# PSUM ring waits ahead of the inverse-transform matmuls in the frequency-mixing stage

A Trainium2 kernel in raw Bass, reviewed for correctness before it was run.

## The reference

~~~python
import numpy as np
import jax
import jax.numpy as jnp
def _softmax(x, axis=-1):
    return jax.nn.softmax(x, axis=axis)
def _gelu(x):
    return jax.nn.gelu(x, approximate=True)
def _silu(x):
    return jax.nn.silu(x)
def _sigmoid(x):
    return jax.nn.sigmoid(x)
def _layernorm(x, axis=-1, eps=1e-05):
    m = jnp.mean(x, axis=axis, keepdims=True)
    v = jnp.var(x, axis=axis, keepdims=True)
    return (x - m) / jnp.sqrt(v + eps)
def _scatter_add(tgt, idx, src, axis=0):
    return tgt.at[idx].add(src)
def _segment_sum(src, seg, n):
    return jax.ops.segment_sum(src, seg, n)
kernel_name = 'mk_metaformer_d1_conv_nchw128_r2_22f4ad'
def setup_inputs(seed: int=0):
    np.random.seed(seed)
    _w = jnp.asarray
    def _rec_inputs():
        import jax
        import jax.numpy as jnp
        _gk = jax.random.key(seed)
        x = -0.0002091 + 1 * jax.random.normal(jax.random.fold_in(_gk, 1), (32, 64, 56, 56), jnp.float32)
        return x
    x = _rec_inputs()
    def _L0_conv_setup():
        import jax, jax.numpy as jnp
        import numpy as np
        BN_EPS = 1e-05
        def binary_activation(x):
            out_fwd = jnp.sign(x)
            m1 = (x < -1.0).astype(x.dtype)
            m2 = (x < 0.0).astype(x.dtype)
            m3 = (x < 1.0).astype(x.dtype)
            out1 = -1.0 * m1 + (x * x + 2.0 * x) * (1.0 - m1)
            out2 = out1 * m2 + (-x * x + 2.0 * x) * (1.0 - m2)
            out3 = out2 * m3 + 1.0 * (1.0 - m3)
            return jax.lax.stop_gradient(out_fwd - out3) + out3
        def binary_conv3x3(x, w, stride=1):
            scale = jax.lax.stop_gradient(jnp.mean(jnp.abs(w), axis=(1, 2, 3), keepdims=True))
            bw_no_grad = jax.lax.stop_gradient(scale * jnp.sign(w))
            cw = jnp.clip(w, -1.0, 1.0)
            bw = bw_no_grad - jax.lax.stop_gradient(cw) + cw
            return jax.lax.conv_general_dilated(x, bw, window_strides=(stride, stride), padding=[(1, 1), (1, 1)], dimension_numbers=('NCHW', 'OIHW', 'NCHW'))
        def batchnorm_inference(y, gamma, beta, mean, var):
            inv = gamma * jax.lax.rsqrt(var + BN_EPS)
            return y * inv[None, :, None, None] + (beta - mean * inv)[None, :, None, None]
        key = jax.random.key(seed)
        k1, k2, k3 = jax.random.split(key, 3)
        N, Cin, Cout, H, W = (32, 64, 64, 56, 56)
        x = jax.random.normal(k1, (N, Cin, H, W), dtype=jnp.float32)
        weight = jax.random.normal(k2, (Cout, Cin, 3, 3), dtype=jnp.float32) * 0.1
        gamma = jnp.ones((Cout,), dtype=jnp.float32)
        beta = jnp.zeros((Cout,), dtype=jnp.float32)
        bn_mean = jnp.zeros((Cout,), dtype=jnp.float32)
        bn_var = jax.random.uniform(k3, (Cout,), dtype=jnp.float32)
        return {'x': x, 'weight': weight, 'gamma': gamma, 'beta': beta, 'bn_mean': bn_mean, 'bn_var': bn_var}
    _L0_conv_all = _L0_conv_setup()
    _L0_conv_in = {k: v for k, v in _L0_conv_all.items() if k in ('weight', 'gamma', 'beta', 'bn_mean', 'bn_var')}
    del _L0_conv_all
    def _L0_ffn_setup():
        import jax, jax.numpy as jnp
        import numpy as np
        PADDED_SL = 4096
        TEMPERATURE = 1.0
        SIGMA_POW = 0.25
        def _stu_conv(phi, u, n):
            b, sl, d = u.shape
            sgn = jnp.where(jnp.arange(sl) % 2 == 0, 1.0, -1.0).astype(u.dtype)
            sgn3 = sgn[None, :, None]
            Vf = jnp.fft.rfft(phi, n=n, axis=0)
            Uf_p = jnp.fft.rfft(u, n=n, axis=1)
            Uf_m = jnp.fft.rfft(u * sgn3, n=n, axis=1)
            U_plus = jnp.fft.irfft(Vf[None, :, :, None] * Uf_p[:, :, None, :], n=n, axis=1)[:, :sl]
            U_minus = jnp.fft.irfft(Vf[None, :, :, None] * Uf_m[:, :, None, :], n=n, axis=1)[:, :sl]
            U_minus = U_minus * sgn[None, :, None, None]
            return (U_plus, U_minus)
        def _compute_spectral(u, sigma, phi, Mpp, Mpm):
            U_plus, U_minus = _stu_conv(phi, u, PADDED_SL)
            s = sigma ** SIGMA_POW
            out = jnp.einsum('btkd,k,kde->bte', U_plus, s, Mpp)
            out = out + jnp.einsum('btkd,k,kde->bte', U_minus, s, Mpm)
            return out
        def _compute_ar_u(Mu, u):
            sl = u.shape[1]
            out = jnp.zeros(u.shape[:2] + (Mu.shape[-1],), dtype=u.dtype)
            for i in range(Mu.shape[0]):
                ui = jnp.pad(u, ((0, 0), (i, 0), (0, 0)))[:, :sl]
                out = out + jnp.einsum('btd,de->bte', ui, Mu[i])
            return out
        def _stu(u, sigma, phi, Mu, Mpp, Mpm):
            return _compute_spectral(u, sigma, phi, Mpp, Mpm) + _compute_ar_u(Mu, u)
        key = jax.random.key(seed)
        ks = jax.random.split(key, 8)
        b, sl, d, K, k_u = (2, 2048, 64, 16, 3)
        x = jax.random.normal(ks[0], (b, sl, d), dtype=jnp.float32)
        sigma = jax.random.uniform(ks[1], (K,), dtype=jnp.float32, minval=0.001, maxval=1.0)
        phi = jax.random.normal(ks[2], (sl, K), dtype=jnp.float32) / np.sqrt(sl)
        M_u = jax.random.normal(ks[3], (4, k_u, d, d), dtype=jnp.float32) * 0.02
        M_phi_plus = jax.random.normal(ks[4], (4, K, d, d), dtype=jnp.float32) * 0.02
        M_phi_minus = jax.random.normal(ks[5], (4, K, d, d), dtype=jnp.float32) * 0.02
        log_weights = jnp.ones((4,), dtype=jnp.float32)
        u01 = jax.random.uniform(ks[6], (4,), dtype=jnp.float32, minval=1e-06, maxval=1.0 - 1e-06)
        gumbel = -jnp.log(-jnp.log(u01))
        return {'x': x, 'sigma': sigma, 'phi': phi, 'M_u': M_u, 'M_phi_plus': M_phi_plus, 'M_phi_minus': M_phi_minus, 'log_weights': log_weights, 'gumbel': gumbel}
    _L0_ffn_all = _L0_ffn_setup()
    _L0_ffn_in = {k: v for k, v in _L0_ffn_all.items() if k in ('sigma', 'phi', 'M_u', 'M_phi_plus', 'M_phi_minus', 'log_weights', 'gumbel')}
    del _L0_ffn_all
    return {'x': x, 'L0_conv_weight': _L0_conv_in['weight'], 'L0_conv_gamma': _L0_conv_in['gamma'], 'L0_conv_beta': _L0_conv_in['beta'], 'L0_conv_bn_mean': _L0_conv_in['bn_mean'], 'L0_conv_bn_var': _L0_conv_in['bn_var'], 'L0_ffn_sigma': _L0_ffn_in['sigma'], 'L0_ffn_phi': _L0_ffn_in['phi'], 'L0_ffn_M_u': _L0_ffn_in['M_u'], 'L0_ffn_M_phi_plus': _L0_ffn_in['M_phi_plus'], 'L0_ffn_M_phi_minus': _L0_ffn_in['M_phi_minus'], 'L0_ffn_log_weights': _L0_ffn_in['log_weights'], 'L0_ffn_gumbel': _L0_ffn_in['gumbel']}
def reference(x, L0_conv_weight, L0_conv_gamma, L0_conv_beta, L0_conv_bn_mean, L0_conv_bn_var, L0_ffn_sigma, L0_ffn_phi, L0_ffn_M_u, L0_ffn_M_phi_plus, L0_ffn_M_phi_minus, L0_ffn_log_weights, L0_ffn_gumbel):
    import jax
    import jax.numpy as jnp
    def _L0_conv_ref(x, weight, gamma, beta, bn_mean, bn_var):
        import jax, jax.numpy as jnp
        import numpy as np
        BN_EPS = 1e-05
        def binary_activation(x):
            out_fwd = jnp.sign(x)
            m1 = (x < -1.0).astype(x.dtype)
            m2 = (x < 0.0).astype(x.dtype)
            m3 = (x < 1.0).astype(x.dtype)
            out1 = -1.0 * m1 + (x * x + 2.0 * x) * (1.0 - m1)
            out2 = out1 * m2 + (-x * x + 2.0 * x) * (1.0 - m2)
            out3 = out2 * m3 + 1.0 * (1.0 - m3)
            return jax.lax.stop_gradient(out_fwd - out3) + out3
        def binary_conv3x3(x, w, stride=1):
            scale = jax.lax.stop_gradient(jnp.mean(jnp.abs(w), axis=(1, 2, 3), keepdims=True))
            bw_no_grad = jax.lax.stop_gradient(scale * jnp.sign(w))
            cw = jnp.clip(w, -1.0, 1.0)
            bw = bw_no_grad - jax.lax.stop_gradient(cw) + cw
            return jax.lax.conv_general_dilated(x, bw, window_strides=(stride, stride), padding=[(1, 1), (1, 1)], dimension_numbers=('NCHW', 'OIHW', 'NCHW'))
        def batchnorm_inference(y, gamma, beta, mean, var):
            inv = gamma * jax.lax.rsqrt(var + BN_EPS)
            return y * inv[None, :, None, None] + (beta - mean * inv)[None, :, None, None]
        residual = x
        out = binary_activation(x)
        out = binary_conv3x3(out, weight, stride=1)
        out = batchnorm_inference(out, gamma, beta, bn_mean, bn_var)
        return out + residual
    def _L0_ffn_ref(x, sigma, phi, M_u, M_phi_plus, M_phi_minus, log_weights, gumbel):
        import jax, jax.numpy as jnp
        import numpy as np
        PADDED_SL = 4096
        TEMPERATURE = 1.0
        SIGMA_POW = 0.25
        def _stu_conv(phi, u, n):
            b, sl, d = u.shape
            sgn = jnp.where(jnp.arange(sl) % 2 == 0, 1.0, -1.0).astype(u.dtype)
            sgn3 = sgn[None, :, None]
            Vf = jnp.fft.rfft(phi, n=n, axis=0)
            Uf_p = jnp.fft.rfft(u, n=n, axis=1)
            Uf_m = jnp.fft.rfft(u * sgn3, n=n, axis=1)
            U_plus = jnp.fft.irfft(Vf[None, :, :, None] * Uf_p[:, :, None, :], n=n, axis=1)[:, :sl]
            U_minus = jnp.fft.irfft(Vf[None, :, :, None] * Uf_m[:, :, None, :], n=n, axis=1)[:, :sl]
            U_minus = U_minus * sgn[None, :, None, None]
            return (U_plus, U_minus)
        def _compute_spectral(u, sigma, phi, Mpp, Mpm):
            U_plus, U_minus = _stu_conv(phi, u, PADDED_SL)
            s = sigma ** SIGMA_POW
            out = jnp.einsum('btkd,k,kde->bte', U_plus, s, Mpp)
            out = out + jnp.einsum('btkd,k,kde->bte', U_minus, s, Mpm)
            return out
        def _compute_ar_u(Mu, u):
            sl = u.shape[1]
            out = jnp.zeros(u.shape[:2] + (Mu.shape[-1],), dtype=u.dtype)
            for i in range(Mu.shape[0]):
                ui = jnp.pad(u, ((0, 0), (i, 0), (0, 0)))[:, :sl]
                out = out + jnp.einsum('btd,de->bte', ui, Mu[i])
            return out
        def _stu(u, sigma, phi, Mu, Mpp, Mpm):
            return _compute_spectral(u, sigma, phi, Mpp, Mpm) + _compute_ar_u(Mu, u)
        T = x.shape[1]
        outs = []
        for i, frac in enumerate((1, 2, 4, 8)):
            xi = x[:, :T // frac]
            si = _stu(xi, sigma, phi, M_u[i], M_phi_plus[i], M_phi_minus[i])
            si = jnp.pad(si, ((0, 0), (0, T - si.shape[1]), (0, 0)))
            outs.append(si)
        y_soft = jax.nn.softmax((log_weights + gumbel) / TEMPERATURE)
        y_hard = jax.nn.one_hot(jnp.argmax(y_soft), 4, dtype=y_soft.dtype)
        weights = y_hard - jax.lax.stop_gradient(y_soft) + y_soft
        stacked = jnp.stack(outs, axis=-1)
        return jnp.sum(stacked * weights, axis=-1)
    def _gn(v, G=32, eps=1e-05):
        B_, C_, H_, W_ = v.shape
        g = v.reshape(B_, G, C_ // G, H_, W_)
        m = jnp.mean(g, axis=(2, 3, 4), keepdims=True)
        s = jnp.var(g, axis=(2, 3, 4), keepdims=True)
        return ((g - m) / jnp.sqrt(s + eps)).reshape(v.shape)
    def _ln_c(v, eps=1e-06):
        m = jnp.mean(v, axis=1, keepdims=True)
        s = jnp.var(v, axis=1, keepdims=True)
        return (v - m) / jnp.sqrt(s + eps)
    def _ln_t(v, eps=1e-05):
        m = jnp.mean(v, axis=-1, keepdims=True)
        s = jnp.var(v, axis=-1, keepdims=True)
        return (v - m) / jnp.sqrt(s + eps)
    def _to_tokens(v):
        B_, C_, H_, W_ = v.shape
        return v.reshape(B_, C_, H_ * W_).transpose(0, 2, 1)
    def _from_tokens(t, like):
        B_, C_, H_, W_ = like.shape
        return t.transpose(0, 2, 1).reshape(B_, C_, H_, W_)
    x = x + _L0_conv_ref(_ln_c(x), L0_conv_weight, L0_conv_gamma, L0_conv_beta, L0_conv_bn_mean, L0_conv_bn_var)
    t = _to_tokens(x)
    t = t + _L0_ffn_ref(_ln_t(t), L0_ffn_sigma, L0_ffn_phi, L0_ffn_M_u, L0_ffn_M_phi_plus, L0_ffn_M_phi_minus, L0_ffn_log_weights, L0_ffn_gumbel)
    x = _from_tokens(t, x)
    return x
_drawn_inputs = setup_inputs
def setup_inputs(seed=0):
    import zlib
    import numpy as np
    out = dict(_drawn_inputs(seed))
    spreads = {'L0_conv_gamma': (1.0, 0.2),
     'L0_conv_beta': (0.0, 0.309),
     'L0_conv_bn_mean': (0.0, 0.1),
     'L0_ffn_log_weights': (1.0, 0.2)}
    factors = {}
    for name, (base, spread) in spreads.items():
        noise = np.random.default_rng([zlib.crc32(name.encode()), seed]).standard_normal(out[name].shape)
        drawn = base * np.exp(spread * noise) if base else spread * noise
        out[name] = jnp.asarray(drawn.astype(out[name].dtype))
    for name, factor in factors.items():
        out[name] = (out[name] * factor).astype(out[name].dtype)
    return out
~~~

## The kernel before

This version passed the check below.

Parts that the change does not touch are left out, as marked.

~~~python
from contextlib import ExitStack
import numpy as np
import concourse.bass as bass
from concourse import mybir
F32 = mybir.dt.float32
BF16 = mybir.dt.bfloat16
F16 = mybir.dt.float16
I32 = mybir.dt.int32
ALU = mybir.AluOpType
ACT = mybir.ActivationFunctionType
AX = mybir.AxisListType.X
NIMG, CH, HGT, WID = 32, 64, 56, 56
TOK = HGT * WID
NBR = 4
KF, KU = 16, 3
PHI_LEN = 2048
NFFT = 4096
NA = 32
NB = TOK // NA
NSLOT = 64
NALPHA = 32
NROW = 2 * NSLOT
NUNIT = NSLOT // 2
NF = 2 * NALPHA
NK = 2 * KF + KU
KI = 64
KROWS = KI + NK
KS = 3 * NK
NPAIR = NIMG // 2
PREFETCHED = (0, 1, NPAIR - 2, NPAIR - 1)
ZCOLS = NIMG * CH + KS
CROWS = 8
NCONV = HGT // CROWS
CW = CROWS * WID
ACH = 4
NTOK = NA // ACH
HALF = NTOK // 2
TW = ACH * 2 * CH
MASKG = 8
NMASK = NA // MASKG
ROWS_A = (NBR - 1) * NK
ROWS_B = NK
M_COLS = CH * CH
M_PIECES = ((0, 0, ROWS_A, 0), (1, 0, ROWS_B, ROWS_A), (1, KI, ROWS_B, ROWS_A))
HALF_TOP = 14
EXPONENT = 0x7F800000
RSQRT_MAGIC = 0x5F3759DF
NEWTON = 3
# ... lines 49 to 52 left out
def constants():
# ... lines 54 to 97 left out
    eye = np.tile(np.eye(NK), (NBR, 1))
    select = np.tile(eye, (1, 3))
# ... lines 100 to 125 left out
RSQRT_STEPS = 2 + 3 * NEWTON
REFINE_STEPS = 4 * NEWTON
# ... lines 128 to 141 left out
def prepare(nc, d, keep):
    with ExitStack() as own:
        def sb(name, shape, dt=F32):
            return own.enter_context(nc.sbuf_tensor(name, shape, dt))
        def sem(name):
            return own.enter_context(nc.semaphore(name))
# ... lines 148 to 164 left out
        p_w = own.enter_context(nc.psum_tensor("p_w", [128, 4, 512], F32))
        p_f = own.enter_context(nc.psum_tensor("p_f", [128, 4, 512], F32))
# ... lines 167 to 317 left out
def norm_and_convolve(nc, d, keep):
    with ExitStack() as own:
        def sb(name, shape, dt=F32):
            return own.enter_context(nc.sbuf_tensor(name, shape, dt))
        def sem(name):
            return own.enter_context(nc.semaphore(name))
# ... lines 324 to 335 left out
        p_cen = own.enter_context(nc.psum_tensor("p_cen", [128, 2, 512], F32))
        p_conv = own.enter_context(nc.psum_tensor("p_conv", [128, 2, 512], F32))
        p_xt = own.enter_context(nc.psum_tensor("p_xt", [128, 2, 512], F32))
        p_rt = own.enter_context(nc.psum_tensor("p_rt", [128, 2, 512], F32))
# ... lines 340 to 535 left out
        def _(dve):
            STEPS = 1 + RSQRT_STEPS + 2 + 2
# ... lines 538 to 613 left out
                                            st2[:, 0, 32 * h:32 * h + 32].unsqueeze(2).to_broadcast([NB, 32, CH]),
                                            ALU.subtract).then_inc(done, 1)
                assert n[0] == STEPS, n[0]
            dve.wait_ge(keep["m_loaded"], 16 * 3 * (NBR + 1))
            for n, (t, at, rows, _) in enumerate(M_PIECES):
                p = slice(at, at + rows)
                peak, w_row = keep["peaks"][p, t:t + 1], keep["w_row"][p, t:t + 1]
                nc.vector.tensor_reduce(peak, keep["m_raw"][t][p, :], AX, ALU.max,
                                        apply_absolute_value=True).then_inc(row_peak_done, 1)
                dve.wait_ge(row_peak_done, n + 1)
                nc.vector.scalar_tensor_tensor(peak, peak, w_row, w_row, ALU.mult, ALU.mult).then_inc(peaks_done, 1)
            two_by_two(dve, NPAIR, body, last_apart=2)
            q = NPAIR - 1
            guess2(q)
            n = [0]
            def link(ins):
                n[0] += 1
                ins.then_inc(rstd2_step, 1)
                dve.wait_ge(rstd2_step, REFINE_STEPS * q + n[0])
            rsqrt_newton(nc, link, st2[:, 3, :], st2[:, 2, :], st2[:, 4, :], st2[:, 5, :])
            dve.wait_ge(u_centered_late, NPAIR)
            for c in range(4):
                v = u_t[q % 2][:, 2 * c:2 * c + 2, :].rearrange("p c (g n) -> p (c g) n", n=CH)
                r = st2[:, 3, 16 * c:16 * c + 16].unsqueeze(2).to_broadcast([NB, 16, CH])
                nc.vector.tensor_tensor(v, v, r, ALU.mult).then_inc(u_done, 1)
PLAN = [("x", 4), ("h", 8), ("inv", 4), ("h", 8), ("mix", 4)]
LAG = 2
RING = 7
def unit_chunks():
    out = []
    for stage, count in PLAN:
        done = sum(1 for name, _, _ in out if name == stage)
        for k in range(done, done + count):
            out.append((stage, k, len(out)))
    return out
def chunk_is_there(stage, u):
    return (u >= LAG) if stage == "inv" else (u < NUNIT)
def chunks_until(u, p, engine=None):
    plan = unit_chunks()
    if isinstance(u, int):
        return sum(1 for w in range(u + 1) for stage, _, at in plan
                   if chunk_is_there(stage, w) and (w < u or at <= p) and engine in (None, at % 2))
    per_unit = sum(1 for _, _, at in plan if engine in (None, at % 2))
    missing = LAG * sum(1 for stage, _, at in plan if stage == "inv" and engine in (None, at % 2))
    return per_unit * u - missing + sum(1 for _, _, at in plan if at <= p and engine in (None, at % 2))
def units(eng, body):
    for u in range(4):
        body(u, u % 2, u // 2 + 1)
    with eng.Fori(2, NUNIT // 2) as h:
        body(2 * h, 0, h + 1)
        body(2 * h + 1, 1, h + 1)
def mix_frequencies(nc, d, keep):
    chunks = unit_chunks()
    NCH = len(chunks)
    assert NCH % RING == 0 and NCH % 2 == 0
    pos = {(s, k): p for s, k, p in chunks}
    with ExitStack() as own:
        def sb(name, shape, dt=F32):
            return own.enter_context(nc.sbuf_tensor(name, shape, dt))
        def sem(name):
            return own.enter_context(nc.semaphore(name))
        z_in = [sb(f"z_in{i}", [128, ZCOLS]) for i in range(2)]
        fwd = [sb(f"fwd{i}", [128, 128]) for i in range(2)]
        inv = [sb(f"inv{i}", [128, 2, 2 * NA]) for i in range(2)]
        xf = sb("xf", [128, NF, NIMG])
        hf = sb("hf", [128, NF, 2, CH])
        y1 = [sb(f"y1_{i}", [128, 16, 128]) for i in range(2)]
        yt = [sb(f"yt{i}", [128, 2, 8, 2, CH]) for i in range(2)]
        wf = [sb(f"wf{i}", [128, 2, 2, 8, CH]) for i in range(2)]
        v_sum = sb("v_sum", [KS, 2, NF], F16)
        v_high = sb("v_high", [KS, 2, NF], F16)
        v_turned = sb("v_turned", [KS, 2, NF], F16)
        m_high = sb("m_high", [KS, CH * CH // 512, CH, 512 // CH], F16)
        m_sta = sb("m_sta", [KS, CH, CH], F16)
        sc = sb("sc", [128, 16])
        ring = own.enter_context(nc.psum_tensor("ring", [128, RING, 512], F32))
        p_v = own.enter_context(nc.psum_tensor("p_v", [128, 512], F32))
        z_loaded = [sem(f"z_loaded{i}") for i in range(2)]
        yt_loaded = [sem(f"yt_loaded{i}") for i in range(2)]
        w_stored = [sem(f"w_stored{i}") for i in range(2)]
        chunk_ready, v_ready, v_rounded, v_saved, reals_fixed, y_stored = (
            sem(n) for n in ("chunk_ready", "v_ready", "v_rounded", "v_saved", "reals_fixed", "y_stored"))
        sp_turn, pool_turn, pe_turn = (sem(n) for n in ("sp_turn", "pool_turn", "pe_turn"))
        m_ready, m_rounded, m_saved, scaled, scale_step = (
            sem(n) for n in ("m_ready", "m_rounded", "m_saved", "scaled", "scale_step"))
        M_CHUNKS = CH * CH // 512
        DCH = 512 // CH
        V_PARTS = 3
        saved = [sem("saved_by_act"), sem("saved_by_dve")]
        M_SCALE, V_SCALE, UNSCALE, M_LOW, V_LOW, V_MINUS = 8, 9, 10, 12, 13, 14
        z_units = d["z"].rearrange("(u r) a c -> u (r a) c", r=4)
        w_units = d["w"].rearrange("(c q) (u s r) a n -> u c s (r a) q n", s=2, r=2, c=2)
        y_in = d["y"].rearrange("t s p n -> t p s n")
        y_out = d["y"].rearrange("t s (j c h i) n -> t h (s j) c (i n)", j=4, c=2, h=2)
        block = own.enter_context(nc.Block())
        @block.sync
        def _(sp):
            def load_z(u, slot):
                sp.dma_start(z_in[slot][:], z_units[u]).then_inc(z_loaded[slot], 16)
                sp.dma_start(fwd[slot][:], d["c_fwd"][u]).then_inc(z_loaded[slot], 16)
            def body(u, slot, use):
                if not known(u, NUNIT - 2, NUNIT - 1):
                    sp.wait_ge(chunk_ready, chunks_until(u, pos["x", 3]))
                    after_wait(sp, sp_turn)
                    load_z(u + 2, slot)
                for e in range(2):
                    sp.wait_ge(saved[e], chunks_until(u, pos["mix", 3], e))
                after_wait(sp, sp_turn)
                sp.dma_start(y_in[slot], y1[slot][:]).then_inc(y_stored, 16)
                sp.wait_ge(y_stored, 16 * u + 16)
                after_wait(sp, sp_turn)
                for h in range(2):
                    sp.dma_start(yt[slot][64 * h:64 * h + 64].rearrange("p c i r e -> p c (i r e)"), y_out[slot, h]
                                 ).then_inc(yt_loaded[slot], 16)
                sp.dma_start(inv[slot][:].rearrange("p r n -> p (r n)"), d["c_inv"][u]).then_inc(yt_loaded[slot], 16)
            def load_x1(n):
                q, tile = PREFETCHED[n], keep["x1_early"][n]
                sp.dma_start(tile[0:NB].rearrange(keep["x1_shapes"][n]), d["x1"][q]).then_inc(keep["x1_early_loaded"], 16)
            sp.wait_ge(keep["z_stored"], 16 * NPAIR + 16)
            load_z(0, 0)
            load_z(1, 1)
            sp.wait_ge(m_saved, M_CHUNKS)
            for u in range(4):
                body(u, u % 2, u // 2 + 1)
            for n in range(len(PREFETCHED)):
                load_x1(n)
            with sp.Fori(2, NUNIT // 2 - 1) as h:
                body(2 * h, 0, h + 1)
                body(2 * h + 1, 1, h + 1)
            for u in (NUNIT - 2, NUNIT - 1):
                body(u, u % 2, u // 2 + 1)
        @block.gpsimd
        def _(pool):
            def store(v, slot):
                for e in range(2):
                    pool.wait_ge(saved[e], chunks_until(v + LAG, pos["inv", 3], e))
                after_wait(pool, pool_turn)
                for c in range(2):
                    for s in range(2):
                        nc.gpsimd.dma_start(w_units[v, c, s], wf[slot][64 * c:64 * c + 64, s].rearrange(
                            "p h (q i) e -> p (h q) (i e)", i=2)).then_inc(w_stored[slot], 16)
            for v in range(2):
                store(v, v)
            with pool.Fori(1, NUNIT // 2 - 1) as h:
                store(2 * h, 0)
                store(2 * h + 1, 1)
            for v in (NUNIT - 2, NUNIT - 1):
                store(v, v % 2)
            for t in range(2):
                pool.wait_ge(w_stored[t], 64 * (NUNIT // 2))
        def bank_free(eng, u, p):
            if not isinstance(u, int):
                w, at = (u, p - RING) if p >= RING else (u - 1, p - RING + NCH)
                eng.wait_ge(saved[at % 2], chunks_until(w, at, at % 2))
                return
            before = [(w, at) for w in range(u + 1) for stage, _, at in chunks
                      if chunk_is_there(stage, w) and at % RING == p % RING and (w < u or at < p)]
            if before:
                w, at = before[-1]
                eng.wait_ge(saved[at % 2], chunks_until(w, at, at % 2))
        def all_saved(eng, u, p):
            for e in range(2):
                eng.wait_ge(saved[e], chunks_until(u, p, e))
        @block.tensor
        def _(pe):
            def filters(u, slot, use):
                pe.wait_ge(z_loaded[slot], 32 * use)
                if not is_first(u):
                    pe.wait_ge(v_saved, V_PARTS * u)
                nc.tensor.matmul(p_v[0:KS, 0:2 * NF], z_in[slot][:, NIMG * CH:ZCOLS], fwd[slot][:],
                                 start=True, stop=True).then_inc(v_ready, 1)
            def x_chunk(u, slot, k, bank):
                for j in range(4):
                    at = CH * (8 * k + 2 * j)
                    mm = nc.tensor.matmul(bank[:, 128 * j:128 * j + 128], z_in[slot][:, at:at + 2 * CH], fwd[slot][:],
                                          start=True, stop=True)
                return mm
            def h_chunk(u, k, bank):
                if k == 0:
                    pe.wait_ge(v_saved, V_PARTS * u + V_PARTS)
                    if is_first(u):
                        pe.wait_ge(reals_fixed, 3)
                for i in range(4):
                    for half, v in enumerate((v_sum, v_turned)):
                        mm = nc.tensor.matmul(bank[CH * half:CH * half + CH, 128 * i:128 * i + 128], m_sta[:, 4 * k + i, :],
                                              v[:].rearrange("k r f -> k (r f)"), start=True, stop=True,
                                              tile_position=(0, CH * half))
                return mm
            def mix_chunk(u, k, bank):
                if k == 0:
                    all_saved(pe, u, pos["h", 15])
                for i in range(4):
                    for j in range(4):
                        f = 16 * k + 4 * i + j
                        mm = nc.tensor.matmul(bank[32 * j:32 * j + 32, 128 * i:128 * i + 128], xf[:, f, :],
                                              hf[:, f, :, :].rearrange("p r e -> p (r e)"),
                                              start=True, stop=True, tile_position=(0, 32 * j))
                return mm
            def inverse(u, slot, use):
                pe.wait_ge(yt_loaded[slot], 48 * (use - 1))
                for k in range(4):
                    bank_free(pe, u, pos["inv", k])
                after_wait(pe, pe_turn)
                for r in range(2):
                    for k in range(4):
                        h, s = divmod(k, 2)
                        rows = slice(32 * k, 32 * k + 32)
                        bank = ring[:, pos["inv", k] % RING, :]
                        for c in range(2):
                            mm = nc.tensor.matmul(bank[64 * c:64 * c + 64, :], inv[slot][rows, r, :],
                                                  yt[slot][rows, c, :, r, :], start=(r == 0), stop=(r == 1),
                                                  tile_position=(32 * k, 64 * c))
                        if r == 1:
                            mm.then_inc(chunk_ready, 1)
            def body(u, slot, use):
                head, tail = not (isinstance(u, int) and u >= NUNIT), not known(u, 0, 1)
                if head:
                    filters(u, slot, use)
                for stage, k, p in chunks:
                    if stage == "inv":
                        if tail and k == 0:
                            inverse(u, slot, use)
                        continue
                    if not head:
                        continue
                    if (stage, k) != ("mix", 0):
                        bank_free(pe, u, p)
                    bank = ring[:, p % RING, :]
                    if stage == "x":
                        mm = x_chunk(u, slot, k, bank)
                    elif stage == "h":
                        mm = h_chunk(u, k, bank)
                    else:
                        mm = mix_chunk(u, k, bank)
                    mm.then_inc(chunk_ready, 1)
            for c in range(M_CHUNKS):
                if c >= RING:
                    pe.wait_ge(m_saved, c - RING + 1)
                half, at = divmod(512 * c, M_COLS // 2)
                last = slice(KI * half, KI * half + ROWS_B)
                nc.tensor.matmul(ring[0:KS, c % RING, :], keep["select"][0][:],
                                 keep["m_raw"][0][:, 512 * c:512 * c + 512], start=True, stop=False)
                nc.tensor.matmul(ring[0:KS, c % RING, :], keep["select"][1][last, :],
                                 keep["m_raw"][1][last, at:at + 512], start=False, stop=True).then_inc(m_ready, 1)
            pe.wait_ge(m_saved, M_CHUNKS)
            units(pe, body)
            body(NUNIT, 0, NUNIT // 2 + 1)
            body(NUNIT + 1, 1, NUNIT // 2 + 1)
        def m_bank(c):
            return ring[0:KS, c % RING, :].rearrange("k (d e) -> k e d", e=CH)
        def saver(eng, which, copy):
            mine = [(stage, k) for stage, k, p in chunks if p % 2 == which]
            first_inv = min(k for stage, k in mine if stage == "inv")
            first_mix = min(k for stage, k in mine if stage == "mix")
            def unit(u, slot, use):
                head, tail = not (isinstance(u, int) and u >= NUNIT), not known(u, 0, 1)
                for stage, k, p in chunks:
                    if p % 2 != which or not (tail if stage == "inv" else head):
                        continue
                    eng.wait_ge(chunk_ready, chunks_until(u, p))
                    bank = ring[:, p % RING, :]
                    if stage == "x":
                        src = bank.rearrange("p (j r f) -> p r f j", r=2, f=NF)
                        for i, r in ((0, 0), (0, 1), (1, 0), (1, 1)):
                            ins = copy(xf[CH * r:CH * r + CH, :, 8 * k + i:8 * k + 8:2], src[CH * i:CH * i + CH, r])
                    elif stage == "h":
                        ins = copy(hf[:, :, :, 4 * k:4 * k + 4], bank.rearrange("p (e r f) -> p f r e", r=2, f=NF))
                    elif stage == "mix":
                        if k == first_mix and not known(u, 0, 1):
                            eng.wait_ge(y_stored, 16 * u - 16)
                        ins = copy(y1[slot][:, 4 * k:4 * k + 4, :].rearrange("p s n -> p (s n)"), bank)
                    else:
                        h, s = divmod(k, 2)
                        if k == first_inv and not known(u, 2, 3):
                            eng.wait_ge(w_stored[slot], 64 * (use - 2))
                        ins = copy(wf[slot][:, s, h, :, :].rearrange("p i e -> p (i e)"), bank)
                    ins.then_inc(saved[which], 1)
            return unit
        @block.scalar
        def _(act):
            def copy(dst, src):
                return nc.scalar.activation(dst, src, ACT.Copy)
            act.wait_ge(scaled, 1)
            for c in range(M_CHUNKS):
                act.wait_ge(m_ready, c + 1)
                nc.scalar.activation(m_high[:, c, :, :], m_bank(c), ACT.Copy, scale=sc[0:KS, M_LOW:M_LOW + 1]
                                     ).then_inc(m_rounded, 1)
            unit = saver(act, 0, copy)
            units(act, unit)
            unit(NUNIT, 0, NUNIT // 2 + 1)
            unit(NUNIT + 1, 1, NUNIT // 2 + 1)
        @block.vector
        def _(dve):
            def copy(dst, src):
                return nc.vector.tensor_copy(dst, src)
            n = [0]
            def link(ins):
                n[0] += 1
                ins.then_inc(scale_step, 1)
                dve.wait_ge(scale_step, n[0])
            def split_filters(u):
                dve.wait_ge(v_ready, u + 1)
                both = p_v[0:KS, 0:2 * NF].rearrange("k (r f) -> k r f", r=2)
                nc.vector.tensor_scalar(v_high[:], both, sc[0:KS, V_LOW:V_LOW + 1], None, ALU.mult).then_inc(v_rounded, 1)
                dve.wait_ge(v_rounded, u + 1)
                scale, minus = sc[0:KS, V_SCALE:V_SCALE + 1], sc[0:KS, V_MINUS:V_MINUS + 1]
                nc.vector.scalar_tensor_tensor(v_sum[:], both, scale, v_high[:], ALU.mult, ALU.subtract
                                               ).then_inc(v_saved, 1)
                nc.vector.scalar_tensor_tensor(v_turned[:, 0, :], both[:, 1, :], minus, v_high[:, 1, :],
                                               ALU.mult, ALU.add).then_inc(v_saved, 1)
                nc.vector.scalar_tensor_tensor(v_turned[:, 1, :], both[:, 0, :], scale, v_high[:, 0, :],
                                               ALU.mult, ALU.subtract).then_inc(v_saved, 1)
                if is_first(u):
                    dve.wait_ge(v_saved, V_PARTS)
                    nc.vector.tensor_copy(v_turned[:, 1, 0:1], v_sum[:, 1, 0:1]).then_inc(reals_fixed, 1)
                    dve.wait_ge(reals_fixed, 1)
                    nc.vector.memset(v_sum[:, 1, 0:1], 0.0).then_inc(reals_fixed, 1)
                    nc.vector.memset(v_turned[:, 0, 0:1], 0.0).then_inc(reals_fixed, 1)
            link(nc.vector.tensor_tensor(sc[:, 0:1], keep["peak"][:, 0:1], keep["peak"][:, 1:2], ALU.max))
            link(nc.vector.tensor_scalar(sc[:, 1:2], keep["peak"][:, 2:3], float(PHI_LEN), 1.0, ALU.mult, ALU.max))
            link(nc.vector.tensor_scalar(sc[:, 0:1], sc[:, 0:1], 2.0 * NBR, 1e-30, ALU.mult, ALU.max))
            link(nc.vector.tensor_scalar(sc[:, 2:4].bitcast(I32), sc[:, 0:2].bitcast(I32), EXPONENT, None,
                                         ALU.bitwise_and))
            link(nc.vector.tensor_scalar(sc[:, 8:10].bitcast(I32), sc[:, 2:4].bitcast(I32), -1.0,
                                         float((2 * 127 + HALF_TOP) << 23), ALU.mult, ALU.add))
            link(nc.vector.tensor_tensor(sc[0:KS, M_LOW:M_LOW + 1], sc[0:KS, M_SCALE:M_SCALE + 1], keep["low"][:, 1:2],
                                         ALU.mult))
            link(nc.vector.tensor_tensor(sc[0:KS, V_LOW:V_LOW + 1], sc[0:KS, V_SCALE:V_SCALE + 1], keep["low"][:, 0:1],
                                         ALU.mult))
            link(nc.vector.tensor_scalar(sc[:, V_MINUS:V_MINUS + 1], sc[:, V_SCALE:V_SCALE + 1], -1.0, None, ALU.mult))
            nc.vector.memset(sc[:, 11:12], 0.0).then_inc(scaled, 1)
            link(nc.vector.scalar_tensor_tensor(sc[:, 10:11], sc[:, 2:3], 2.0 ** (-2 * HALF_TOP), sc[:, 3:4],
                                                ALU.mult, ALU.mult))
            link(nc.vector.tensor_scalar(keep["last"][:], keep["last"][:], sc[:, UNSCALE:UNSCALE + 1], None, ALU.mult))
            for c in range(M_CHUNKS):
                dve.wait_ge(m_rounded, c + 1)
                nc.vector.scalar_tensor_tensor(m_sta[:, :, DCH * c:DCH * c + DCH], m_bank(c),
                                               sc[0:KS, M_SCALE:M_SCALE + 1], m_high[:, c, :, :],
                                               ALU.mult, ALU.subtract).then_inc(m_saved, 1)
            unit = saver(dve, 1, copy)
            def body(u, slot, use):
                if not (isinstance(u, int) and u >= NUNIT):
                    split_filters(u)
                unit(u, slot, use)
            units(dve, body)
            body(NUNIT, 0, NUNIT // 2 + 1)
            body(NUNIT + 1, 1, NUNIT // 2 + 1)
def finish(nc, d, keep):
    with ExitStack() as own:
        def sb(name, shape, dt=F32):
            return own.enter_context(nc.sbuf_tensor(name, shape, dt))
        def sem(name):
            return own.enter_context(nc.semaphore(name))
        w_in = [sb(f"w_in{i}", [NROW, NA * 128]) for i in range(2)]
        x1_in = [sb(f"x1_in{i}", [NB, NA * 128]) for i in range(2)]
        out_sb = [sb(f"out_sb{i}", [128, NB, NA]) for i in range(2)]
        p_out = own.enter_context(nc.psum_tensor("p_out", [128, 4, 512], F32))
        p_turn = own.enter_context(nc.psum_tensor("p_turn", [128, 4, 512], F32))
        w_loaded = [sem(f"w_loaded{i}") for i in range(2)]
        x1_loaded = [sem(f"x1_loaded{i}") for i in range(2)]
        out_stored = [sem(f"out_stored{i}") for i in range(2)]
        out_ready, summed, turned, out_saved = (sem(n) for n in ("out_ready", "out_summed", "out_turned", "out_saved"))
        sp_turn, pool_turn = sem("sp_turn"), sem("pool_turn")
        w_pairs = d["w"].rearrange("q r a n -> q r (a n)")
        out_pairs = d["out"].rearrange("(q i) c h w -> q (i c) (h w)", i=2)
        BANKS, LAG = 4, 2
        block = own.enter_context(nc.Block())
        def x1_of(q, slot):
            if known(q, *PREFETCHED):
                n = PREFETCHED.index(q)
                return keep["x1_early"][n][0:NB].rearrange(keep["x1_shapes"][n])
            return x1_in[slot][:]
        @block.sync
        def _(sp):
            def load_w(q, slot):
                sp.dma_start(w_in[slot][:], w_pairs[q]).then_inc(w_loaded[slot], 16)
            def load_x1(q, slot):
                sp.dma_start(x1_in[slot][:], d["x1"][q]).then_inc(x1_loaded[slot], 16)
            def body(q, slot, use):
                if known(q, NPAIR - 1):
                    return
                if not is_first(q):
                    sp.wait_ge(out_ready, NTOK * q)
                    after_wait(sp, sp_turn)
                load_w(q + 1, 1 - slot)
                if is_first(q):
                    load_x1(2, 0)
                    load_x1(3, 1)
                elif not known(q + 1, 2, 3, *PREFETCHED):
                    sp.wait_ge(turned, NTOK * q)
                    after_wait(sp, sp_turn)
                    load_x1(q + 1, 1 - slot)
            load_w(0, 0)
            for q in range(4):
                body(q, q % 2, q // 2 + 1)
            with sp.Fori(2, NPAIR // 2 - 2) as h:
                body(2 * h, 0, h + 1)
                body(2 * h + 1, 1, h + 1)
            for q in range(NPAIR - 4, NPAIR):
                body(q, q % 2, q // 2 + 1)
        @block.gpsimd
# ... lines 1015 to 1082 left out
def build(nc, d):
    d["z"] = nc.dram_tensor("z_scratch", [NROW, NA, ZCOLS], F32).ap()
    d["w"] = nc.dram_tensor("w_scratch", [NPAIR, NROW, NA, 128], F32).ap()
    d["y"] = nc.dram_tensor("y_scratch", [2, 16, 128, 128], F32).ap()
    d["x1"] = nc.dram_tensor("x1_scratch", [NPAIR, NB, NA * 128], F32).ap()
    with ExitStack() as ctx:
        def sb(name, shape, dt=F32):
            return ctx.enter_context(nc.sbuf_tensor(name, shape, dt))
        keep = {
# ... lines 1092 to 1103 left out
            "m_loaded": ctx.enter_context(nc.semaphore("m_loaded")),
            "z_sb": sb("z_sb", [NROW, NTOK, TW]),
            "z_stored": ctx.enter_context(nc.semaphore("z_stored")),
            "x1_early_loaded": ctx.enter_context(nc.semaphore("x1_early_loaded")),
        }
        with ExitStack() as early:
            keep["x_in"] = [early.enter_context(nc.sbuf_tensor(f"x_in{i}", [128, TOK], F32)) for i in range(2)]
            keep["x_loaded"] = [early.enter_context(nc.semaphore(f"x_loaded{i}")) for i in range(2)]
            keep["pad"] = early.enter_context(nc.sbuf_tensor("signs_padded", [128, HGT + 2, WID + 2], BF16))
# ... lines 1113 to 1118 left out
_INS = {
# ... lines 1120 to 1124 left out
def kernel(**inputs):
# ... lines 1126 to 1130 left out
    for name, a in {**given, **constants()}.items():
        arrays["in_" + name] = a
        d[name] = nc.dram_tensor("in_" + name, a.shape, mybir.dt.from_np(a.dtype), kind="ExternalInput").ap()
    d["out"] = nc.dram_tensor("out_dram", given["x"].shape, F32, kind="ExternalOutput").ap()
# ... lines 1135 to 1138 left out
~~~

## The change

The inverse transform of a unit fills four consecutive chunks of the seven-bank PSUM ring, and the tensor engine asks before starting whether those banks have been evacuated. The savers work in order, and even and odd chunks each have their own semaphore. A wait for a later chunk therefore covers an earlier chunk of the same parity. The change keeps only the waits for the last two inverse chunks, one per saver, and saves two semaphore waits per unit on the tensor queue.

~~~diff
--- before.py
+++ after.py
@@ -810,9 +810,9 @@
                                               start=True, stop=True, tile_position=(0, 32 * j))
                 return mm
             def inverse(u, slot, use):
                 pe.wait_ge(yt_loaded[slot], 48 * (use - 1))
-                for k in range(4):
+                for k in (2, 3):
                     bank_free(pe, u, pos["inv", k])
                 after_wait(pe, pe_turn)
                 for r in range(2):
                     for k in range(4):
~~~

## The check

The check is the build for the chip, then a run in the instruction-level simulator with its race detector on. The run must end, and the outputs must be finite and agree with the reference within bounds. The ways it can end:

A. it passes
B. a data race: two accesses to the same memory (SBUF, PSUM or DRAM) that nothing orders, a PSUM bank conflict among them
C. a semaphore race: a wait that different increments can meet, or an increment or clear that is not ordered with a wait and can change what the wait sees
D. deadlock or hang: instructions wait on each other for ever, whether the build finds the cycle, the simulator stops, or the run times out
E. NaN or inf turns up in an output or on the way
F. wrong values: finite, but they differ from the reference by more than the check allows
G. a read of memory that was never written or still holds another tile's data, or an access out of bounds
H. the build refuses the kernel: no space, an operand or instruction that the hardware rules do not allow, or a check of the builder such as low-precision accumulation
I. the chip stops the program with an error

## The review, before the run

**Layout.** `PLAN` places x at 0–3, h0–7 at 4–11, inv at 12–15, h8–15 at 16–23 and mix at 24–27. With `RING = 7`, the inverse chunks use banks 5, 6, 0 and 1. Even positions are saved by ACT on `saved[0]`, odd ones by DVE on `saved[1]`.

**Ordinary units (2 to 31).** `bank_free` for positions 12, 13, 14, 15 looks back to 5, 6, 7, 8.
- Position 14 waits on `saved[1]` for chunk 7. That implies chunk 5, which position 12 needs.
- Position 15 waits on `saved[0]` for chunk 8. That implies chunk 6, which position 13 needs.

Each saver runs in order and its semaphore only rises, so the two removed waits are redundant here. The integer branch (u = 2, 3) and the symbolic branch (4 to 31) agree.

**Units 0 and 1.** `tail` is false, so `inverse` is not called.

**Unit 32, `body(NUNIT, 0, ...)`.** `head` is false, and `chunk_is_there` admits only inv chunks in this unit. The look-back in `bank_free` therefore reaches unit 31:
- inv0, bank 5: last user is (31, 26), mix 2, saved by ACT.
- inv1, bank 6: last user is (31, 27), mix 3, saved by DVE.
- inv2, bank 0: last user is (31, 21), h13, saved by DVE.
- inv3, bank 1: last user is (31, 22), h14, saved by ACT.

The order is turned round: banks 5 and 6 now hold the newest chunks, and banks 0 and 1 hold older ones. Waiting for k = 2 and 3 no longer covers k = 0 and 1.

In counts, units 0–30 give 14·31 − 4 = 430 on each semaphore.
- Bank 5 needs `saved[0]` ≥ 444, and bank 6 needs `saved[1]` ≥ 444.
- The surviving waits ask for `saved[1]` ≥ 441 and `saved[0]` ≥ 442.
- `all_saved(pe, u, pos["h", 15])` before mix 0 of unit 31 already demanded 442 on both, so the surviving waits add nothing.

**Other possible orderings for unit 32.**
- `pe.wait_ge(yt_loaded[slot], 48 * (use - 1))` is 48·16 on slot 0. That is the reload of unit 30; sync started it after unit 30's mix saves, and nothing of unit 31 enters that chain.
- `bank_free` for mix 1–3 of unit 31 reaches only chunks 18–20.
- `after_wait(pe, pe_turn)` takes the tensor engine's own turn semaphore. Its body is not shown, but nothing visible lets it stand for an ACT or DVE copy.
- `chunk_ready` orders the tensor engine before the savers, not the reverse.

So the first matmuls of `inverse(32)` write `bank[64 * c:64 * c + 64, :]` of bank 5 with `start=(r == 0)`. Nothing orders them after ACT's `copy(y1[slot]..., bank)` of mix 2. Bank 6 has the same fault against DVE's copy of mix 3. The Trainium skill's PSUM page says the hardware does not arbitrate a tensor write against another engine's read of one bank and quadrant. The reload may happen to delay the tensor engine, but that is timing and not an ordering. A race detector should report it. Without one, `y1` of unit 31 could take inverse data.

**Unit 33.** The look-back gives (32, 12) to (32, 15). Waits for 14 on `saved[0]` and 15 on `saved[1]` cover 12 and 13. Safe.

**Other checks.**
- Deadlock: waits are only removed and all increments stay. Safe.
- Semaphore counts: `chunk_ready`, `saved`, `yt_loaded` and `w_stored` keep their totals. Safe.
- Shapes, dtypes, tile positions and accumulation flags are untouched. Safe.
- `yt`, `inv` and `wf` reuse keeps its own waits. Safe.
- Uninitialised reads: none are added.

Least trust: the two removed waits at `body(NUNIT, 0, NUNIT // 2 + 1)`, banks 5 and 6.

A 4%, B 90%, C 1%, D 1%, E 0.5%, F 2.5%, G 0.5%, H 0.3%, I 0.2%.

Forecast: B.

## The result

The version failed with a data race.

~~~text
PsumBankConflict: PSUM bank conflict (core 0): PE WRITE(ring) and the earlier Activation READ(ring) both use PSUM bank 5, partitions 0-31, and nothing orders them: the earlier instruction is Activation instruction #1384 and engine PE is only synchronized with Activation instructions through #1382. Two engines may not access one 2048-byte PSUM bank within the same 32-partition quadrant at the same time, reads included and whether or not their bytes overlap (here partitions 0-127 on Activation and 0-63 on PE): the bank is one single-ported RAM per partition and the hardware does not arbitrate. On trn2 the NEFF runs to completion and NRT reports TRAINIUM_NC_ERROR_TYPE_PSUM_COLLISION (NRT_EXEC_COMPLETED_WITH_ERR, code 1004), a colliding read can return corrupted data and a colliding Activation or DVE write is mostly dropped; measured for every pairing of a PE write, an Activation read or write and a DVE read or write in one block, clean across quadrants and across banks. Order the two with a semaphore wait, or put them on different banks. (neuron-cc's scheduler fences such pairs, in a pass concourse does not run; Tile serializes the accesses to each PSUM bank.)
Prior Instruction I-5713 : ACT Activation wait:S[chunk_ready]>=R[Activation_tmp_5710] out=[dt.float32@y1_1_set+1024:[[2048, 128], [1, 512]]] in=[dt.float32@ring_set+2560:[[3584, 128], [1, 512]], 0, 1, 0] func=ActivationFunctionType.Copy  update:S[saved_by_act]++1
Current Instruction I-5376 :  PE Matmult out=[dt.float32@ring_set+2560:[[3584, 64], [1, 512]]] in=[dt.float32@yt0_set:[[2048, 32], [128, 8], [1, 64]], dt.float32@inv0_set:[[128, 32], [1, 64]]] start_tensor_calc=True stop_tensor_calc=False tile_size=(32, 64) tile_position=(0, 0) 
~~~

## The repair

A later version passed the same check. Against the failing version:

~~~diff
--- before.py
+++ after.py
@@ -805,19 +805,19 @@
                 for i in range(4):
                     for j in range(4):
                         f = 16 * k + 4 * i + j
                         mm = nc.tensor.matmul(bank[32 * j:32 * j + 32, 128 * i:128 * i + 128], xf[:, f, :],
                                               hf[:, f, :, :].rearrange("p r e -> p (r e)"),
                                               start=True, stop=True, tile_position=(0, 32 * j))
                 return mm
             def inverse(u, slot, use):
                 pe.wait_ge(yt_loaded[slot], 48 * (use - 1))
-                for k in (2, 3):
+                for k in range(4) if isinstance(u, int) else (2, 3):
                     bank_free(pe, u, pos["inv", k])
                 after_wait(pe, pe_turn)
                 for r in range(2):
                     for k in range(4):
                         h, s = divmod(k, 2)
                         rows = slice(32 * k, 32 * k + 32)
                         bank = ring[:, pos["inv", k] % RING, :]
                         for c in range(2):
                             mm = nc.tensor.matmul(bank[64 * c:64 * c + 64, :], inv[slot][rows, r, :],
~~~

## Why

The fault is the narrowed loop in `inverse`: `for k in (2, 3):` followed by `bank_free(pe, u, pos["inv", k])`. It drops the waits for inverse chunks 0 and 1, at positions 12 and 13, which use ring banks 5 and 6.

In a unit that runs all its chunks, the drop is harmless. The last users of the four banks are then positions 5, 6, 7 and 8 of the same unit. Each saver works in order on its own rising semaphore, so the wait for 7 covers 5 and the wait for 8 covers 6.

`body(NUNIT, 0, NUNIT // 2 + 1)` is different. In unit 32, `chunk_is_there` admits only inverse chunks, so `bank_free` looks back into unit 31. The last users are these:

- bank 5: position 26, mix 2, needs `saved[0]` at 444
- bank 6: position 27, mix 3, needs `saved[1]` at 444
- bank 0: position 21, needs `saved[1]` at 441
- bank 1: position 22, needs `saved[0]` at 442

Banks 5 and 6 now hold the newest chunks. The surviving waits ask for 441 and 442, and `all_saved(pe, u, pos["h", 15])` before mix 0 of unit 31 had already demanded 442 on both. When unit 32's inverse begins, the tensor engine is known to be ordered only after ACT's save of position 22. Mix 0 and mix 2, increments 443 and 444, come after that.

The message fits. The prior instruction reads `ring_set+2560`, which is 5 · 512 and so bank 5. It writes `y1_1_set+1024`, which is row 8 of `y1[1]`, that is mix 2 of an odd unit. The current instruction reads `yt0` and `inv0` and writes 64 partitions of bank 5 from tile position (0, 0). That is the first matmul of an even unit's inverse: r = 0, k = 0, c = 0.

Inside units 2 to 31, chunk 5 of the same unit had already waited for the previous unit's mix 2, so the pair can only be units 31 and 32. The tool's gap, #1384 against #1382, equals the gap between 444 and 442. How the tool numbers instructions is not shown, so that match is supporting evidence only.

The repair is the line `for k in range(4) if isinstance(u, int) else (2, 3):`. In unit 32, `u` is a Python integer, so k = 0 brings back the wait for `saved[0]` ≥ 444. That places the bank 5 write after ACT's copy. k = 1 brings back `saved[1]` ≥ 444 for bank 6. This is a real ordering and not a silenced check, and the version with it passed.

The same line also restores the two removed waits in each of units 2, 3 and 33, where they are redundant. In unit 33 the look-back gives positions 12 to 15 of unit 32, and the waits for 14 and 15 cover 12 and 13. The symbolic branch keeps `(2, 3)`. That the repaired version passes agrees with the removed waits being redundant in units 4 to 31.

The evidence does not settle three things. The run names only bank 5; a report for bank 6 against DVE's copy of mix 3 follows from the code but was not run. In the simulated order the ACT read came first, so whether any value would have come out wrong is not shown. A narrower repair that restores the two waits only for u = `NUNIT` should also serve; not run.

## On a chip

Yes, if the write and the copy overlap: the Trainium skill's PSUM page and the tool message both say that a tensor write and an ACT read of one bank and quadrant are not arbitrated, that the run ends with status 1004, and that the read can return corrupted data. By the code, a tensor write that arrives before the copy would put inverse data into `y1` of unit 31 and so into the output. How often the two would meet on a chip is not shown.

## The review in hindsight

The review was right in both letter and place. The deciding step was to follow `bank_free` into the drain unit, where only inverse chunks exist: "The order is turned round: banks 5 and 6 now hold the newest chunks, and banks 0 and 1 hold older ones."

It then put numbers on the gap, 444 needed against 441 and 442 asked. It also closed the other ways the ordering could have arisen, `all_saved`, `yt_loaded` and the bank waits of mix 1 to 3. The message names the pair it predicted: ACT's copy of mix 2 from bank 5 and the tensor engine's first inverse write. Its claim about bank 6 follows from the same arithmetic but was not reported by the run.

## What to carry to other kernels

When a wait is removed because a later wait on the same semaphore covers it, check that the order of the awaited counts holds in every trip, including the first units and the drain units where some stages are skipped. In a ring of banks, the last user of a slot can change when stages drop out, so work out the last user and its count for each such unit. A redundancy that is true for the loop body can be kept there while the peeled units keep all their waits, as the repair here does.
